# A change to a kernel

A Trainium2 kernel in raw Bass. Each change is traced through the code before it is run; then its result is given, and at the end why.

## The inputs

From the reference program:

~~~python
kernel_name = 'mk_xattn_seq_d2_seqx_r2_c9be3d'
~~~

The reference program's inputs, by name, type and shape:

~~~text
x: float32 [8, 100, 512]
ctx_1024: float32 [8, 722, 512]
L0_xattn_wq: float32 [512, 512]
L0_xattn_bq: float32 [512]
L0_xattn_wk: float32 [512, 512]
L0_xattn_bk: float32 [512]
L0_xattn_wv: float32 [512, 512]
L0_xattn_bv: float32 [512]
L0_xattn_wo: float32 [512, 512]
L0_xattn_bo: float32 [512]
L0_xattn_ln1_g: float32 [512]
L0_xattn_ln1_b: float32 [512]
L0_xattn_ln2_g: float32 [512]
L0_xattn_ln2_b: float32 [512]
L0_xattn_w1: float32 [512, 2048]
L0_xattn_b1: float32 [2048]
L0_xattn_w2: float32 [2048, 512]
L0_xattn_b2: float32 [512]
L1_xattn_Wq: float32 [512, 1024]
L1_xattn_Wk: float32 [512, 1024]
L1_xattn_Wv: float32 [512, 1024]
L1_xattn_Wfc: float32 [1024, 512]
L1_xattn_gamma: float32 [512]
L1_xattn_beta: float32 [512]
~~~

## The kernel

This version passes the check below. Parts that the changes do not touch are left out, as marked.

~~~python
import math
from contextlib import ExitStack
import concourse.bass as bass
from concourse import mybir
P = 128
B, SQ, SK, E = 8, 100, 722, 512
ROWS = B * SQ
ET = E // P
KT = -(-SK // P)
KROWS = [min(P, SK - P * t) for t in range(KT)]
HALF = SK // 2
RT = -(-ROWS // P)
RROWS = [min(P, ROWS - P * t) for t in range(RT)]
QHALF = ROWS // 2
# ... lines 15 to 17 left out
WS = 256.0
NCB = 4
HG = 4
# ... lines 21 to 36 left out
    def sb(self, name, shape, dt=F32):
        return self.stack.enter_context(self.nc.sbuf_tensor(f"{self.name}_{name}", shape, dt))
    def ps(self, name, shape, dt=F32):
        return self.stack.enter_context(self.nc.psum_tensor(f"{self.name}_{name}", shape, dt))
    def sem(self, name):
        self.sems.append(self.nc.alloc_semaphore(f"{self.name}_{name}"))
        return self.sems[-1]
# ... lines 44 to 64 left out
            self.w32 = sc.sb("w32", [P, 2, ET, E])
            self.loaded = [sc.sem(f"w_loaded{i}") for i in range(2)]
            self.hi_made, self.lo_made = sc.sem("w_hi_made"), sc.sem("w_lo_made")
# ... lines 68 to 92 left out
        stats = sc.sb("stats", [P, RT, 6])
        mv = sc.sb("mv", [P, RT, 2])
        rstd = sc.sb("rstd", [P, RT])
        half_power = sc.sb("half_power", [P, 1])
# ... lines 97 to 245 left out
def columns_stage(nc, name, xT, w, m_tiles, func, bias_col, scale, outT, split=()):
    kt = xT.shape[2]
    with Scope(nc, name) as sc:
# ... lines 249 to 253 left out
        uses = [(m, n) for m in range(m_tiles) for n in range(2)]
        side = {3 + 3 * n: n for n in range(len(weight_split.jobs))}
        @blk.tensor
        def _(pe):
            for u, (m, n) in enumerate(uses):
# ... lines 259 to 261 left out
                for k in range(kt):
                    for a, b in PARTS:
                        last = pe.matmul(acc[:, u % 4, :QHALF], w[:, a, k, m * P:(m + 1) * P],
# ... lines 265 to 291 left out
class Slots:
    def __init__(self, layer):
        self.layer = layer
        self.groups = 4 if layer == 0 else 2
        self.n = KT * self.groups
        self.heads = HG * self.groups
        at = [0, 1, 2, 3, 6, 7, 8, 9, 12, 13, 14, 18, 19, 20] if layer == 0 else [0, 0, 1, 1, 2, 2, 3, 3, 4, 6, 7, 8, 10, 11]
        self.proj = [[a for a in range(14) if at[a] == j] for j in range(self.n)]
        self.evac = [(self.proj[j - 1][-1:] if j else []) + self.proj[j][:-1] for j in range(self.n)]
# ... lines 301 to 312 stand in the diff
    def misc(self, prep, proj, scores, outs):
        uses = []
        for j in range(self.n):
            g, t = divmod(j, KT)
            if prep and j in self.ctx:
                uses.append(("ctx", self.ctx[j]))
            if outs and j == self.out_t:
                uses.append(("out", 0))
            if t == MAX_T and (scores if g < self.groups - 1 else proj):
                uses.append(("max", g))
        return uses
# ... lines 324 to 338 stand in the diff
    NG, NH, U = sl.groups, sl.heads, sl.units
    DK = 32 if layer == 0 else 64
    HPT = P // DK
    MR = 96 if layer == 0 else 64
    VC = 2 * DK + 1
    OC = VC if layer == 0 else DK + 1
    NPROJ = 14
    NSTACK = 3 * HPT
    NQ = 1 if layer == 0 else 3
    QM = queries[1].shape[3] // P
# ... lines 349 to 351 left out
    with Scope(nc, f"attn{layer}") as sc:
# ... lines 353 to 376 left out
        pv_sb = late("pv_sb", [P, 2, HG, OC])
        orecip = sc.sb("orecip", [P, 2, HG])
        o32 = late("o32", [P, E])
        oparts = late("oparts", [P, 2, E], F16)
# ... lines 381 to 383 left out
        if layer == 0:
            osum = sc.sb("osum", [P, HG, DK])
            c32 = sc.sb("c32", [P, NCB, E])
            cparts = sc.sb("cparts", [P, 2, 2, E], F16)
            stats = sc.sb("stats", [P, 2, 6])
# ... lines 389 to 395 stand in the diff
            weights = (w_k, w_v, queries[1])
            f32_at = lambda flat, n, size: flat[:, n:n + 2 * size].bitcast(F32)
            as_weight = lambda v: v.rearrange("p (k n) -> p k n", n=E)
            k_room = kstack[0][:, 1].rearrange("p h s -> p (h s)")
            v_room = vflat[:, KT * NH * VC:]
            p_room = probs[:].rearrange("p g a t c -> p (g a t c)")
# ... lines 402 to 427 stand in the diff
            RING = QM
            q_rows = lambda a, m: qT[:, a, m]
# ... lines 430 to 435 left out
        p_max = sc.ps("p_max", [P, 2, 512])
        p_sc = sc.ps("p_sc", [P, 2, 512])
        p_pv = sc.ps("p_pv", [P, 512])
        misc32 = sc.ps("misc", [P, 512])
# ... lines 440 to 454 left out
        if layer == 0:
            c_loaded = [sc.sem(f"c_loaded{i}") for i in range(NCB)]
            c_hi_made, c_lo_made, k_lo_made = (sc.sem(n) for n in ("c_hi_made", "c_lo_made", "k_lo_made"))
# ... lines 458 to 479 stand in the diff
            first = (NSLOT - n) // 2 + 1
            return [divmod(j - first, ET)] if isinstance(s, int) and s == U and first <= j < first + n else []
        def load_next_weights(sp):
            sp.wait_ge(proj_ready, NPROJ * U)
            for i, (src, _hi, _lo) in enumerate(next_weights):
# ... lines 485 to 487 left out
        def prob_lo(eng, u, g, t):
            r = KROWS[t]
            eng.wait_ge(p_hi_made, (u * NG + g) * KT + (t + 1))
            eng.tensor_tensor(probs[:r, g % 2, 1, t, :HG * SQ], p32[:r, t % 3, :], probs[:r, g % 2, 0, t, :HG * SQ],
                              ALU.subtract).then_inc(p_lo_made[t % 2], 1)
        def steps(step):
            for s in range(1 - layer, U + 2):
                step(s, s % 2, s // sl.per, s // sl.per % 2, sl.kind(s))
        @blk.sync
        def _(sp):
# ... lines 498 to 513 stand in the diff
            def store_ctxT(b):
                if b == 0:
                    sp.wait_ge(turn_copied, KT)
                else:
                    sp.wait_ge(misc_freed, sl.misc_count(b - 1, ("ctx", KT - 1)))
# ... lines 519 to 550 left out
            def stack_k(u, par, i):
# ... lines 552 to 555 left out
                tiles = slice(2 * i, 2 * i + 2)
                for j in range(HPT):
                    heads = slice(2 * HPT * i + j, 2 * HPT * (i + 1), HPT)
                    part = lambda a: knat[DK * j:DK * j + DK, tiles, a, :]
                    if layer == 0:
                        for row, a in enumerate((0, 1, 0)):
                            sp.dma_start(kstack[0][DK * row:DK * row + DK, par, heads, :], part(a)).then_inc(stacked[i], 16)
                    else:
                        sp.dma_start(kstack[0][:DK, par, heads, :], part(0)).then_inc(stacked[i], 16)
                        sp.dma_start(kstack[0][DK:, par, heads, :], part(1)).then_inc(stacked[i], 16)
                        sp.dma_start(kstack[1][:DK, par, heads, :], part(0)).then_inc(stacked[i], 16)
            def first_queries(tiles):
                sp.wait_ge(q_lo_made, 2 * tiles.stop)
                for j in range(HPT):
                    heads = slice(HPT * tiles.start + j, HPT * tiles.stop, HPT)
                    for row, a in enumerate((0, 0, 1)):
                        sp.dma_start(qstack[0][DK * row:DK * row + DK, 0, heads, :],
                                     qT[DK * j:DK * j + DK, a, tiles, 0, :SQ]).then_inc(q_first, 16)
            def place_onehot(pars):
                sp.wait_ge(onehot_seeded, HG)
                rows = kstack[-1][MR:MR + 2 * HG]
                for par in pars:
                    for g in range(NG):
                        if par or g:
                            sp.dma_start(rows[:, par, HG * g:HG * g + HG, :], rows[:, 0, 0:HG, :]).then_inc(onehot_placed[par], 16)
            if layer == 0:
                def unit(u, prep):
# ... lines 583 to 593 left out
                    if u + 2 < U:
                        load_ctx_tile(u + 2, 2)
                        load_ctx_tile(u + 2, 3)
# ... lines 597 to 599 left out
                def load_col(dst, src, sem):
                    sp.dma_start(dst[:], src.rearrange("(k p) -> p k", p=P), allow_slow_non_contiguous=True).then_inc(sem, 16)
                def load_x(T):
# ... lines 603 to 618 stand in the diff
                sp.dma_start(bv_row, bv_d.partition_broadcast(P)).then_inc(bv_loaded, 16)
# ... lines 620 to 636 stand in the diff
                place_onehot([1])
            else:
# ... lines 639 to 661 left out
        def _(pe):
# ... lines 663 to 665 left out
            def ctx_transposes(b, t):
# ... lines 667 to 669 left out
                for a in range(2):
                    for k in range(ET):
                        o = (a * ET + k) * P
                        last = pe.transpose(misc16[:, o:o + r], cparts[:r, t % 2, a, k * P:(k + 1) * P], ident16[:r, :r])
                last.then_inc(misc_ready, 1)
            def project(u, par, cpar, a):
                n_use = NPROJ * u + a
                if not (isinstance(u, int) and n_use < 2):
                    pe.wait_ge(proj_freed, NPROJ * u + (a - 1))
                if layer == 0 and a < 2:
                    if u == 0:
                        pe.wait_ge(turn_copied, (3, KT)[a])
                    else:
                        pe.wait_ge(misc_freed, sl.misc_count(u - 1, ("ctx", (2, KT - 1)[a])))
                if layer == 1 and a == 0 and par == 0:
                    pe.wait_ge(ctxT_moved[cpar], 16 * (u // 4 + 1))
                c0 = 0 if layer == 0 else E * par
                bank = p_proj[:, a % 2, :]
                j = 0
                for k in range(ET):
                    for wa, ca in PARTS:
                        flags = dict(start=(j == 0), stop=(j == 3 * ET - 1))
                        if a < 8:
                            m, n = divmod(a, 2)
                            last = pe.matmul(bank[:, :HALF], w_k[:, wa, k, c0 + m * P:c0 + (m + 1) * P],
                                             ctxT[:, cpar, ca, k, n * HALF:(n + 1) * HALF], **flags)
                        else:
                            t = a - 8
                            r = KROWS[t]
                            last = pe.matmul(bank[:r, :], ctxT[:, cpar, ca, k, P * t:P * t + r],
                                             w_v[:, wa, k, c0:c0 + E], **flags)
                        j += 1
                last.then_inc(proj_ready, 1)
            def max_scores(u, par, g, hh):
                n_use = (u * NG + g) * HG + hh
                h = HG * g + hh
                if layer == 0 and u == 0:
                    if hh == 0 and g < 2:
                        pe.wait_ge(q_first, 16 * 3 * HPT * (g + 1))
                elif hh == 0 and g == 0:
                    pe.wait_ge(q_loaded[par], 16 * NQ * (u // 2 if layer == 0 and par == 0 else u // 2 + 1))
                if h % (2 * HPT) == 0:
                    pe.wait_ge(stacked[h // (2 * HPT)], 16 * NSTACK * (u + 1))
                if not (isinstance(u, int) and n_use < 1):
                    pe.wait_ge(max_made, n_use)
                kr = MR if layer == 0 else P
                for n in range(2):
                    last = pe.matmul(p_max[:SQ, n, :HALF], qstack[0][:kr, par, h, :],
                                     kstack[0][:kr, par, h, n * HALF:(n + 1) * HALF], start=True, stop=True)
                last.then_inc(max_ready, 1)
# ... lines 720 to 723 left out
            def scores(s, u, par, g, t):
# ... lines 725 to 734 left out
                for hh in range(HG):
                    h = HG * g + hh
                    out = p_sc[:r, t % 2, hh * SQ:(hh + 1) * SQ]
                    if layer == 0:
                        last = pe.matmul(out, kstack[0][:MR + 2 * HG, par, h, P * t:P * t + r],
                                         qstack[0][:MR + 2 * HG, par, h, :], start=True, stop=True)
                    else:
                        pe.matmul(out, kstack[0][:, par, h, P * t:P * t + r], qstack[0][:, par, h, :], start=True, stop=False)
                        last = pe.matmul(out, kstack[1][:MR + 2 * HG, par, h, P * t:P * t + r],
                                         qstack[1][:MR + 2 * HG, par, h, :], start=False, stop=True)
                last.then_inc(sc_ready, 1)
            def times_v(u, par, g, hh):
# ... lines 747 to 758 left out
                for t in range(KT):
# ... lines 760 to 766 left out
                    else:
                        pe.matmul(p_pv[:, o:o + OC], ph, v[:, :OC], start=first, stop=False)
                        pe.matmul(p_pv[:, o:o + DK], ph, v[:, OC:], start=False, stop=False)
                        last = pe.matmul(p_pv[:, o:o + OC], pl, v[:, :OC], start=False, stop=end)
                if hh == HG - 1:
                    last.then_inc(pv_ready, 1)
            def out_transposes(s):
                pe.wait_ge(o_lo_made, s - 1)
                misc_wait(s, ("out", 0))
                for a in range(2):
                    for k in range(ET):
                        o = (a * ET + k) * P
                        last = pe.transpose(misc16[:, o:o + SQ], oparts[:SQ, a, k * P:(k + 1) * P], ident16[:SQ, :SQ])
# ... lines 780 to 813 left out
            def project_queries(u):
# ... lines 815 to 818 left out
                for k in range(ET):
                    for i, (wa, xa) in enumerate(PARTS):
# ... lines 821 to 835 stand in the diff
                    last = pe.matmul(misc32[:, ET * n + m:ET * n + m + 1], b_sum[:, m * P:(m + 1) * P], ones_mean[:, 0:1],
                                     start=True, stop=True)
                last.then_inc(bias_ready, 1)
            def turn(i):
                pe.wait_ge(*((c_lo_made, i + 1) if i < KT else (x_lo_made, i - KT + 1)))
                if i >= 2:
                    pe.wait_ge(turn_copied, i - 1)
                r = KROWS[i] if i < KT else RROWS[i - KT]
                src = cparts[:, i % 2] if i < KT else x_stage[:, (i - KT) % 2]
                for a in range(2):
                    for k in range(ET):
# ... lines 847 to 881 stand in the diff
                pe.wait_ge(bqs_made, 1)
            for u in range(2 * QM):
                project_queries(u)
                if layer == 0 and 2 <= u:
# ... lines 886 to 895 stand in the diff
        @blk.scalar
        def _(act):
# ... lines 898 to 923 left out
            def ctx_copy(b, t):
                r = KROWS[t]
                act.wait_ge(misc_ready, sl.misc_count(b - 1, ("ctx", t)))
                act.wait_ge(proj_ready, NPROJ * (b - 1))
                if b >= 2:
                    act.wait_ge(ctxT_moved[b % 2], 16 * (b // 2))
                act.copy(ctxT[:, b % 2, :, :, P * t:P * t + r],
                         misc16.rearrange("p (a k s) -> p a k s", a=2, k=ET)[:, :, :, :r]).then_inc(misc_freed, 1)
# ... lines 932 to 962 left out
            def step(s, par, b, cpar, kind):
                prep, proj, has_scores, outs = kind
                for j in range(sl.n):
# ... lines 966 to 968 left out
                        if j > 0:
                            prob_hi(s - 1, *divmod(j - 1, KT))
# ... lines 971 to 977 stand in the diff
                    if outs and j == sl.out_hi_t:
                        out_hi(s)
                    for i, k in next_tiles(s, j):
                        act.wait_ge(next_loaded, 16 * len(next_weights))
                        act.activation(next_weights[i][1][:, k], next_w32[i][:, k], ACT.Identity, scale=WS).then_inc(next_hi_made, 1)
                    if proj:
                        for a in sl.evac[j]:
                            evacuate(s, par, a)
                if has_scores:
# ... lines 987 to 993 stand in the diff
                if T >= 2:
                    act.wait_ge(turned, KT + T - 1)
                act.activation(x_stage[:r, T % 2, 0, :], x32[:r, T], ACT.Identity, scale=x_rstd[:r, T:T + 1]).then_inc(x_hi_made, 1)
            def turn_copy(i):
                r = KROWS[i] if i < KT else RROWS[i - KT]
                dst = ctxT[:, 0, :, :, P * i:P * i + r] if i < KT else queries[0][:, :, :, P * (i - KT):P * (i - KT) + r]
                act.wait_ge(turned, i + 1)
# ... lines 1001 to 1046 left out
        def _(dve):
            def ctx_stats(b, t):
                r = KROWS[t]
                src, sem, count = context_tile(b, t)
                dve.wait_ge(sem, count)
                dve.bn_stats(stats[:r, t % 2, :], src[:r]).then_inc(stats_made, 1)
                dve.drain()
                dve.bn_aggr(mv[:r, t, :], stats[:r, t % 2, :]).then_inc(mv_made, 1)
            def ctx_var(b):
                dve.wait_ge(mv_made, (b + 1) * KT)
                if b >= 1:
                    dve.wait_ge(rstd_made, b)
                dve.tensor_scalar(var[:], mv[:, :, 1], eps, WS * WS, ALU.add, ALU.mult).then_inc(var_made, 1)
            def ctx_lo(b, t):
# ... lines 1061 to 1063 left out
                dve.tensor_tensor(cparts[:r, t % 2, 1, :], src[:r], cparts[:r, t % 2, 0, :], ALU.subtract).then_inc(c_lo_made, 1)
            def ctx_copy(b, t):
                r = KROWS[t]
                dve.wait_ge(misc_ready, sl.misc_count(b - 1, ("ctx", t)))
                dve.wait_ge(proj_ready, NPROJ * (b - 1))
                if b >= 2:
# ... lines 1070 to 1075 stand in the diff
                                         ALU.add, ALU.subtract).then_inc(k_lo_made, 1)
            def take_max(u, g, hh):
                n_use = (u * NG + g) * HG + hh
                dve.wait_ge(max_ready, n_use + 1)
                if hh == 0 and not (isinstance(u, int) and n_use == 0):
                    dve.wait_ge(nm_made, u * NG + g)
                dve.tensor_reduce(nmax[:SQ, hh:hh + 1], p_max[:SQ, :, :HALF], AX.XY, ALU.max, negate=True).then_inc(max_made, 1)
# ... lines 1083 to 1132 left out
            def step(s, par, b, cpar, kind):
                prep, proj, has_scores, outs = kind
                for j in range(sl.n):
# ... lines 1136 to 1165 left out
                    if layer == 0 and prep:
                        if j in sl.c_lo:
                            ctx_lo(s + 1, sl.c_lo[j])
                        for i in sl.stat.get(j, ()):
# ... lines 1170 to 1177 stand in the diff
                        dve.wait_ge(next_hi_made, ET * i + (k + 1))
                        dve.scalar_tensor_tensor(next_weights[i][2][:, k], next_w32[i][:, k], WS, next_weights[i][1][:, k],
                                                 ALU.mult, ALU.subtract)
# ... lines 1181 to 1185 left out
            def split_queries(u):
# ... lines 1187 to 1190 left out
                if layer == 1:
                    dve.tensor_copy(q_rows(0, m)[:, n], p32[:, u % 3, :]).then_inc(q_hi_made, 1)
                dve.wait_ge(q_hi_made, u + 1)
# ... lines 1194 to 1204 stand in the diff
                dve.bn_stats(stats[:r, T % 2, :], x32[:r, T]).then_inc(stats_made, 1)
                dve.drain()
                dve.bn_aggr(x_mv[:r, T, :], stats[:r, T % 2, :]).then_inc(x_mv_made, 1)
            def x_lo(T):
                r = RROWS[T]
                dve.wait_ge(x_hi_made, T + 1)
                dve.scalar_tensor_tensor(x_stage[:r, T % 2, 1, :], x32[:r, T], x_rstd[:r, T:T + 1], x_stage[:r, T % 2, 0, :],
                                         ALU.mult, ALU.subtract).then_inc(x_lo_made, 1)
            dve.tensor_tensor(onehot[MR:MR + 2 * HG, :], ident[MR:MR + 2 * HG, MR:MR + HG],
                              ident[MR:MR + 2 * HG, MR + HG:MR + 2 * HG], ALU.add).then_inc(onehot_made, 1)
# ... lines 1215 to 1220 stand in the diff
            if layer == 1:
                dve.memset(probs[:, :, :, :, HG * SQ:], 0.0)
                dve.memset(vbuf[:, :, :, :, DK:DK + 1], 1.0)
            dve.memset(bias_col[:], score_bias).then_inc(padded, 1)
            dve.wait_ge(onehot_made, 1)
            for hh in range(HG):
                dve.tensor_copy(kstack[-1][MR:MR + 2 * HG, 0, hh, :],
                                onehot[MR:MR + 2 * HG, hh:hh + 1].to_broadcast([2 * HG, SK])).then_inc(onehot_seeded, 1)
# ... lines 1229 to 1248 stand in the diff
                    evacuate(0, 0, a)
                    if a == 1:
                        dve.wait_ge(bias_ready, 1)
                        dve.wait_ge(bk_loaded, 16)
                        dve.scalar_tensor_tensor(kb_col[:], misc32[:, 0:ET], float(E), bk_col[:], ALU.mult, ALU.add).then_inc(kb_made, 1)
                        dve.wait_ge(kb_made, 1)
                    for what, *which in work:
                        if what == "centre":
# ... lines 1257 to 1262 stand in the diff
                            dve.wait_ge(x_mv_made, RT)
                            dve.tensor_scalar(x_var[:], x_mv[:, :, 1], eps, None, ALU.add).then_inc(x_var_made, 1)
                        if what == "x_split":
                            x_lo(*which)
# ... lines 1267 to 1295 stand in the diff
                dve.memset(vbuf[:, 1, :, :, DK:DK + 1], 1.0)
                dve.memset(probs[:, :, :, :, HG * SQ:], 0.0).then_inc(pads_zeroed, 1)
            steps(step)
        @blk.gpsimd
# ... lines 1300 to 1309 stand in the diff
                out = o32[:SQ, cols].rearrange("p (h d) -> p h d", d=DK)
                recip = orecip[:SQ, g % 2, :].rearrange("p (h o) -> p h o", o=1).to_broadcast([SQ, HG, DK])
                pool.wait_ge(recip_made, G + 1)
                if g == 0 and not (isinstance(u, int) and u == 0):
                    pool.wait_ge(o_lo_made, u)
                if layer == 0:
                    pool.tensor_tensor(osum[:SQ], pv_sb[:SQ, g % 2, :, :DK], pv_sb[:SQ, g % 2, :, DK + 1:], ALU.add).then_inc(o_summed, 1)
# ... lines 1317 to 1348 left out
            def column_sum(dst, n, col, sem, count):
                c = done[0]
                pool.tensor_scalar(dst, w32[n][:, 0], col[:, 0:1], None, ALU.mult).then_inc(pool_done, 1)
                for k in range(1, ET):
                    pool.wait_ge(pool_done, c + 2 * k - 1)
                    pool.tensor_scalar(pool_tmp, w32[n][:, k], col[:, k:k + 1], None, ALU.mult).then_inc(pool_done, 1)
                    pool.wait_ge(pool_done, c + 2 * k)
# ... lines 1356 to 1383 stand in the diff
def bass_two_cross_attentions(nc, x, ctx, wq, bq, wk, bk, wv, bv, wo, bo, ln1_g, ln1_b, ln2_g, ln2_b, w1, b1, w2, b2,
                              wq1, wk1, wv1, wfc, gamma, beta, out):
# ... lines 1386 to 1388 left out
    q0_d = nc.dram_tensor("q0_stack", [3 * 32, H, ROWS], F16, kind="Internal").ap()
    q1_d = nc.dram_tensor("q1_parts", [2, H, 64, ROWS], F16, kind="Internal").ap()
    ctxT_d = nc.dram_tensor("ctx_turned", [B, P, 2, ET, SK], F16, kind="Internal").ap()
    rstd_d = nc.dram_tensor("rstd_rows", [B, KT * P], F32, kind="Internal").ap()
# ... lines 1393 to 1401 left out
    with Scope(nc, "kernel") as top:
        ident = top.sb("ident", [P, P])
        ident16 = top.sb("ident16", [P, P], F16)
        ones_mean = top.sb("ones_mean", [P, P])
# ... lines 1406 to 1408 left out
        with Scope(nc, "l0") as l0:
# ... lines 1410 to 1413 left out
            vb_row = l0.sb("vb_row", [P, E])
# ... lines 1415 to 1418 left out
        with Scope(nc, "kv1") as kv1:
# ... lines 1420 to 1422 left out
            with Scope(nc, "mlp") as m:
# ... lines 1424 to 1426 left out
                with Scope(nc, "proj0") as pr:
                    g_row, b_row, bo_row = (pr.sb(n, [P, E]) for n in ("g_row", "b_row", "bo_row"))
                    rows_stage(nc, "rows_wo", ident16, x_rows, w=w_qo, lhs=[x_parts], bias=bo_row, norm=(1e-5, g_row, b_row),
                               keep=x1, xT=x_parts,
                               vectors=[(bo_row, bo), (g_row, ln2_g), (b_row, ln2_b)], late_vectors=[(b2_row, b2), (b1_col, b1)],
                               split=[(src[:, k:k + 2], hi[:, k:k + 2], lo[:, k:k + 2]) for src, hi, lo in part_jobs(columns(w1), w1p)
# ... lines 1433 to 1468 left out
~~~

## The check

Each version is built for the chip and then run in the instruction-level simulator with its race detector on. The run must end, and the outputs must be finite and agree with the reference within bounds. A version can fail by a data race, a semaphore race, a deadlock, NaN or inf, wrong values, a read of memory that it has not written, or a refusal by the build. The simulator fills memory that was never written with NaN and refuses most reads of bytes that still belong to an earlier tile. The race detector takes semaphore waits and drains, with what follows from them, as order. Queue order serves between TensorE's matmuls and transposes, except in the row-tile case below; on another engine it does not order a compute instruction's write after an earlier compute instruction's read, whatever the distance. It also counts as data races, when nothing orders them, two engines on one PSUM bank and 32-partition quadrant, reads included; two matmuls from different row tiles of one tiling mode into one bank and quadrant; and two Pool instructions in which different Q7 cores both read or both write the same 16 partitions, the cores being counted from each operand's start partition. A wait on an engine's compute instruction covers its earlier compute instructions. Most reads of SBUF or PSUM bytes last written under another tensor's name are refused, padding included.

## Change 1, to the kernel above

~~~diff
--- before.py
+++ after.py
@@ -301,12 +301,11 @@
         self.evac[-1] = self.evac[-1] + self.proj[-1][-1:]
         self.k_hi = {3: 0, 5: 1, 9: 2, 11: 3}
         self.k_lo = {4: 0, 6: 1, 10: 2, 12: 3}
-        self.stat = {0: [0], 5: [1], 11: [2, 3], 16: [4, 5]}
-        self.var_t = 17
-        self.c_hi = {0: 0, 1: 1, 6: 2, 7: 3, 16: 4, 17: 5}
-        self.c_lo = {1: 0, 2: 1, 7: 2, 8: 3, 17: 4, 18: 5}
-        self.ctx = {2: 0, 5: 1, 8: 2, 12: 3, 18: 4, 20: 5} if layer == 0 else {}
-        self.by_vector = (1, 5)
+        self.stat = {0: [0], 5: [1], 11: [2], 16: [3, 4], 17: [5]}
+        self.var_t, self.row_t = 17, 20
+        self.c_hi = {0: 0, 4: 1, 6: 2, 10: 3, 16: 4, 17: 5}
+        self.c_lo = {1: 0, 5: 1, 7: 2, 11: 3, 17: 4, 18: 5}
+        self.ctx = {2: 0, 7: 1, 8: 2, 12: 3, 18: 4, 23: 5} if layer == 0 else {}
         self.out_hi_t, self.out_lo_t, self.out_t = (10, 12, 14) if layer == 0 else (7, 8, 9)
         self.units = B if layer == 0 else 2 * B
         self.per = self.units // B
@@ -324,15 +323,10 @@
     def kind(self, s):
         return (s // self.per + 1 < B if isinstance(s, int) else True, s < self.units, 1 <= s <= self.units, s >= 2)
     def misc_count(self, s, use):
-        before = 0
-        if isinstance(s, int):
-            for q in range(s):
-                before += len(self.misc(*self.kind(q)))
-            return before + self.misc(*self.kind(s)).index(use) + 1
-        for q in range(2):
-            before += len(self.misc(*self.kind(q)))
-        steady = self.misc(*self.kind(2))
-        return (s - 2) * len(steady) + (before + steady.index(use) + 1)
+        uses = [self.misc(*self.kind(q)) for q in range(s + 1)]
+        if self.layer == 0:
+            uses[0] = [("ctx", t) for t in range(KT)] + [("max", self.groups - 1)]
+        return sum(len(u) for u in uses[:-1]) + uses[-1].index(use) + 1
 def attention(nc, layer, ctx_d, ctxT_d, q_d, w_k, w_v, kb_col, vb_row, ident, ident16, eps, score_bias, outT,
               next_weights, queries, room=None, opening=None):
     sl = Slots(layer)
@@ -389,7 +383,8 @@
             mv = sc.sb("mv", [P, KT, 2])
             var = sc.sb("var", [P, KT])
             half_power = sc.sb("half_power", [P, RT])
-            rstd = sc.sb("rstd", [P, 2, KT])
+            rstd = sc.sb("rstd", [P, 2, 32])
+            rstd_turned = sc.sb("rstd_turned", [P, 2, 32])
             rrow = sc.sb("rrow", [P, 2, SK])
             kscaled = sc.sb("kscaled", [P, 2, SK])
             x_d, w_d, vectors_d, q_scale, ones_mean, rstd_d = opening
@@ -402,26 +397,27 @@
             x32 = f32_at(k_room, 0, RT * E).rearrange("p (i n) -> p i n", n=E)
             w32 = [as_weight(f32_at(v_room, 0, ET * E)), as_weight(f32_at(ctxT[:, 1].rearrange("p a k s -> p (a k s)"), 0, ET * E)), as_weight(f32_at(k_room, 2 * RT * E, ET * E))]
             x_stage = v_room[:, 2 * ET * E:2 * ET * E + 4 * E].rearrange("p (i a n) -> p i a n", i=2, a=2)
-            first_c = [kscaled[:, i, :E] for i in range(KT - NCB)]
+            first_c = [kscaled[:, i, :E] for i in range(KT - NCB)] + [f32_at(v_room, 2 * E * i, E) for i in range(KT - NCB)]
             gain_mean = o32[:].rearrange("p (k n) -> p k n", n=P)
+            bias_spread = pv_sb[:].rearrange("p i h c -> p (i h c)")[:, :E].rearrange("p (k n) -> p k n", n=P)
             wg = [as_weight(f32_at(p_room, 2 * ET * E * i, ET * E)) for i in range(2)]
             bv_row = f32_at(p_room, 4 * ET * E, E)
-            w_sum, b_sum = pv_sb[:].rearrange("p i h c -> p (i h c)")[:, :E], oparts[:].rearrange("p a n -> p (a n)").bitcast(F32)
+            b_sum = oparts[:].rearrange("p a n -> p (a n)").bitcast(F32)
             pool_tmp = f32_at(qstack[0][:, 1].rearrange("p h s -> p (h s)"), 0, E)
-            g_col, b_col, bk_col, bq_col, bq_scaled = (sc.sb(n, [P, ET]) for n in (
-                "g_col", "b_col", "bk_col", "bq_col", "bq_scaled"))
+            g_col, b_col, bk_col, bq_col, bq_scaled, g_scaled = (sc.sb(n, [P, ET]) for n in (
+                "g_col", "b_col", "bk_col", "bq_col", "bq_scaled", "g_scaled"))
             x_mv, x_var, x_rstd = sc.sb("x_mv", [P, RT, 2]), sc.sb("x_var", [P, RT]), sc.sb("x_rstd", [P, RT])
-            (g_loaded, b_loaded, bk_loaded, bq_loaded, bv_loaded, gain_made, w_summed, mean_ready, w_centred, w_hi_made, w_lo_made,
+            (g_loaded, b_loaded, bk_loaded, bq_loaded, bv_loaded, gain_made, gain_spread, mean_ready, w_centred, w_hi_made, w_lo_made,
              b_summed, bias_ready, biases_scaled, kb_made, vb_made, bqs_made, x_mv_made, x_var_made, x_rstd_made, x_hi_made,
-             x_lo_made, pool_done, pads_zeroed, turned, turn_copied, q_first) = (sc.sem(n) for n in (
-                 "g_loaded", "b_loaded", "bk_loaded", "bq_loaded", "bv_loaded", "gain_made", "w_summed", "mean_ready", "w_centred",
+             x_lo_made, pool_done, pads_zeroed, turned, turn_copied, q_first, rstd_cleared) = (sc.sem(n) for n in (
+                 "g_loaded", "b_loaded", "bk_loaded", "bq_loaded", "bv_loaded", "gain_made", "gain_spread", "mean_ready", "w_centred",
                  "w_hi_made", "w_lo_made", "b_summed", "bias_ready", "biases_scaled", "kb_made", "vb_made", "bqs_made",
                  "x_mv_made", "x_var_made", "x_rstd_made", "x_hi_made", "x_lo_made", "pool_done", "pads_zeroed",
-                 "turned", "turn_copied", "q_first"))
-            first_c_loaded = [sc.sem(f"first_c_loaded{i}") for i in range(KT - NCB)]
+                 "turned", "turn_copied", "q_first", "rstd_cleared"))
+            first_c_loaded = [sc.sem(f"first_c_loaded{i}") for i in range(2 * (KT - NCB))]
             w_loaded = [sc.sem(f"w_loaded{i}") for i in range(3)]
             x_loaded = [sc.sem(f"x_loaded{T}") for T in range(RT)]
-            rstd_stored = sc.sem("rstd_stored")
+            rstd_stored, rstd_turned_made = sc.sem("rstd_stored"), sc.sem("rstd_turned_made")
             rrow_loaded = [sc.sem(f"rrow_loaded{i}") for i in range(2)]
         if layer == 0:
             qT = k_room[:, :2 * ET * ROWS].rearrange("p (a m n r) -> p a m n r", a=2, m=ET, n=2)
@@ -458,22 +454,22 @@
             stats_made, mv_made, var_made, rstd_made = (sc.sem(n) for n in ("stats_made", "mv_made", "var_made", "rstd_made"))
             p_mean = [p_max[:, 0, :], p_max[:, 1, :], p_pv[:]]
             p_turn = p_sc[:].bitcast(F16).rearrange("p i (a k s) -> p i a k s", a=2, k=ET)
-            early = [[("centre", 1, 0), ("centre", 1, 1)], [("centre", 1, 2), ("centre", 1, 3)], [("split", 1, 0), ("split", 1, 1)],
-                     [("split", 1, 2), ("split", 1, 3)], [("x_stats", 4)], [("x_stats", 5), ("x_stats", 6), ("x_var",)],
-                     [("centre", 2, 0), ("x_split", 0)], [("x_split", 1), ("centre", 2, 1)],
-                     [("x_split", 2), ("centre", 2, 2), ("split", 2, 0)], [("x_split", 3), ("centre", 2, 3), ("split", 2, 1)],
-                     [("x_split", 4), ("split", 2, 2), ("x_split", 5)], [("x_split", 6), ("split", 2, 3), ("value_bias",), ("query_bias",)]]
+            early = [[("centre", 1, 0), ("centre", 1, 1)], [("centre", 1, 2), ("centre", 1, 3)], [("split", 1, 0), ("split", 1, 1), ("x_stats", 2)],
+                     [("split", 1, 2), ("split", 1, 3), ("x_stats", 3)], [("x_stats", 4)], [("x_stats", 5), ("x_stats", 6), ("x_var",)],
+                     [("centre", 2, 0), ("centre", 2, 1)], [("centre", 2, 2), ("centre", 2, 3), ("split", 2, 0)],
+                     [("x_split", 0), ("split", 2, 1), ("value_bias",)], [("x_split", 1), ("split", 2, 2), ("c_stats", 0)],
+                     [("x_split", 2), ("x_split", 3), ("split", 2, 3), ("c_stats", 1)], [("x_split", 4), ("x_split", 5), ("x_split", 6), ("query_bias",)]]
             NEARLY = len(early)
         blk = sc.block()
         def ring(b, t):
-            n = b * KT + t
-            if n < NCB:
-                return n
-            return n - (KT - NCB) if n >= KT else None
+            if b < 2:
+                return NCB * b + t if t < NCB else None
+            return b * KT + t - 2 * (KT - NCB)
         def context_tile(b, t):
             n = ring(b, t)
             if n is None:
-                return first_c[t - NCB], first_c_loaded[t - NCB], 16
+                i = (KT - NCB) * b + t - NCB
+                return first_c[i], first_c_loaded[i], 16
             return c32[:, n % NCB, :], c_loaded[n % NCB], 16 * (n // NCB + 1)
         def next_tiles(s, j):
             n = ET * len(next_weights)
@@ -498,16 +494,18 @@
             def load_ctx_tile(b, t):
                 n, r = ring(b, t), KROWS[t]
                 if n is not None and n >= NCB:
-                    used = n - NCB + 1 if n < 2 * NCB else n - NCB + 1 + (KT - NCB)
+                    used = n - NCB + (0 if n < 2 * NCB else KT - NCB if n < 3 * NCB else 2 * (KT - NCB)) + 1
                     sp.wait_ge(c_lo_made, used)
                     sp.wait_ge(stats_made, used)
                 dst, sem, _count = context_tile(b, t)
                 sp.dma_start(dst[:r], ctx_d[b, P * t:P * t + r, :]).then_inc(sem, 16)
             def store_rstd(b):
-                sp.wait_ge(rstd_made, b + 1)
-                sp.dma_start(rstd_d[b].rearrange("(t p) -> p t", p=P), rstd[:, b % 2, :], allow_slow_non_contiguous=True).then_inc(rstd_stored, 16)
+                sp.wait_ge(rstd_turned_made, b + 1)
+                for i in range(P // 32):
+                    sp.dma_start(rstd_d[b].rearrange("(t i p) -> i t p", p=32, i=P // 32)[i],
+                                 rstd_turned[32 * i:32 * i + KT, b % 2, :]).then_inc(rstd_stored, 16)
             def load_rrow(b):
-                sp.wait_ge(rstd_stored, 16 * (b + 1))
+                sp.wait_ge(rstd_stored, 16 * (P // 32) * (b + 1))
                 if b >= 2:
                     sp.wait_ge(proj_freed, NPROJ * (b - 2) + 8)
                 sp.dma_start(rrow[:, b % 2, :], rstd_d[b, :SK].partition_broadcast(P)).then_inc(rrow_loaded[b % 2], 16)
@@ -603,16 +601,18 @@
                     r = RROWS[T]
                     sp.dma_start(x32[:r, T], x_d[P * T:P * T + r, :]).then_inc(x_loaded[T], 16)
                 g_d, b_d, bk_d, bq_d, bv_d = vectors_d
-                load_col(g_col, g_d, g_loaded)
                 for t in range(2):
                     load_ctx_tile(0, t)
-                sp.dma_start(w32[0], w_d[0]).then_inc(w_loaded[0], 16)
+                load_col(g_col, g_d, g_loaded)
                 for t in range(2, KT):
                     load_ctx_tile(0, t)
+                sp.dma_start(w32[0], w_d[0]).then_inc(w_loaded[0], 16)
                 load_col(b_col, b_d, b_loaded)
                 load_col(bk_col, bk_d, bk_loaded)
+                for T in range(2):
+                    load_x(T)
                 sp.dma_start(w32[1], w_d[1]).then_inc(w_loaded[1], 16)
-                for T in range(RT):
+                for T in range(2, RT):
                     load_x(T)
                 sp.dma_start(w32[2], w_d[2]).then_inc(w_loaded[2], 16)
                 load_col(bq_col, bq_d, bq_loaded)
@@ -620,17 +620,19 @@
                 place_onehot([0])
                 store_rstd(0)
                 load_rrow(0)
+                for t in range(NCB):
+                    load_ctx_tile(1, t)
                 store_ctxT(0)
-                for t in range(4):
+                sp.wait_ge(w_centred, ET)
+                sp.wait_ge(b_summed, 1)
+                for t in range(NCB, KT):
                     load_ctx_tile(1, t)
                 for i in range(2):
                     stack_k(0, 0, i)
                 first_queries(slice(0, 1))
-                for t in range(4, KT):
-                    load_ctx_tile(1, t)
-                first_queries(slice(1, QM))
                 store_rstd(1)
                 load_rrow(1)
+                first_queries(slice(1, QM))
                 for m in range(QM):
                     store_queries(m)
                 queries_stored()
@@ -821,15 +823,18 @@
                         last = pe.matmul(p_sc[:, n, :QHALF], w[:, wa, k, m * P:(m + 1) * P],
                                          xT[:, xa, k, n * QHALF:(n + 1) * QHALF], start=(k + i == 0), stop=(k == ET - 1 and i == 2))
                 last.then_inc(q_acc_ready, 1)
-            def first_mean():
+            def weight_mean(n):
                 pe.wait_ge(gain_made, ET)
-                pe.wait_ge(w_loaded[0], 16)
+                pe.wait_ge(w_loaded[n], 16)
                 for k in range(ET):
-                    last = pe.matmul(p_mean[0], gain_mean[:, k, :], w32[0][:, k], start=(k == 0), stop=(k == ET - 1))
+                    last = pe.matmul(p_mean[n], gain_mean[:, k, :], w32[n][:, k], start=(k == 0), stop=(k == ET - 1))
                 last.then_inc(mean_ready, 1)
-            def weight_mean(n):
-                pe.wait_ge(w_summed, n)
-                pe.matmul(p_mean[n], ones_mean[:], w_sum, start=True, stop=True).then_inc(mean_ready, 1)
+            def value_bias():
+                pe.wait_ge(gain_spread, ET)
+                pe.wait_ge(w_centred, 2 * ET)
+                for k in range(ET):
+                    last = pe.matmul(p_max[:, 0, :], bias_spread[:, k, :], w32[1][:, k], start=(k == 0), stop=(k == ET - 1))
+                last.then_inc(bias_ready, 1)
             def bias_col_sum(i, n):
                 pe.wait_ge(b_summed, i + 1)
                 for m in range(ET):
@@ -847,35 +852,29 @@
                         last = pe.transpose(p_turn[:, i % 2, a, k, :r], src[:r, a, k * P:(k + 1) * P], ident16[:r, :r])
                 last.then_inc(turned, 1)
             if layer == 0:
-                for i in range(2):
+                for i in range(4):
                     turn(i)
-                first_mean()
-                for i in range(2, KT):
+                weight_mean(0)
+                for i in range(4, KT):
                     turn(i)
+                weight_mean(1)
+                weight_mean(2)
                 pe.wait_ge(w_lo_made, ET)
                 project(0, 0, 0, 0)
                 project(0, 0, 0, 1)
                 bias_col_sum(0, 0)
-                weight_mean(1)
-                for a in range(2, 6):
+                for a in range(2, 8):
                     project(0, 0, 0, a)
-                weight_mean(2)
-                for a in range(6, 8):
-                    project(0, 0, 0, a)
-                pe.wait_ge(b_summed, 2)
-                pe.wait_ge(w_centred, 2 * ET)
-                pe.matmul(p_max[:, 0, :], ones_mean[:], b_sum, start=True, stop=True).then_inc(bias_ready, 1)
+                value_bias()
                 pe.wait_ge(w_lo_made, 2 * ET)
                 project(0, 0, 0, 8)
+                project(0, 0, 0, 9)
                 turn(KT)
-                project(0, 0, 0, 9)
+                project(0, 0, 0, 10)
                 turn(KT + 1)
-                turn(KT + 2)
-                project(0, 0, 0, 10)
-                turn(KT + 3)
-                bias_col_sum(2, 1)
+                bias_col_sum(1, 1)
                 project(0, 0, 0, 11)
-                for i in range(KT + 4, KT + RT):
+                for i in range(KT + 2, KT + RT):
                     turn(i)
                 pe.wait_ge(turn_copied, KT + RT)
                 pe.wait_ge(w_lo_made, 3 * ET)
@@ -886,10 +885,11 @@
                     ctx_transposes(1, u - 2)
             pe.wait_ge(q_made, 2 * QM)
             if layer == 0:
-                for a in range(NEARLY, NPROJ):
+                pe.wait_ge(vb_made, 1)
+                for hh, a in enumerate(range(NEARLY, NPROJ)):
                     project(0, 0, 0, a)
-                pe.wait_ge(vb_made, 1)
-                for hh in range(HG):
+                    max_scores(0, 0, 0, hh)
+                for hh in range(NPROJ - NEARLY, HG):
                     max_scores(0, 0, 0, hh)
                 max_transposes(0, 1, NG - 1)
             steps(step)
@@ -971,7 +971,7 @@
                     if layer == 0 and prep:
                         if j in sl.c_hi:
                             ctx_hi(b + 1, sl.c_hi[j])
-                        if j in sl.ctx and sl.ctx[j] not in sl.by_vector:
+                        if j in sl.ctx:
                             ctx_copy(b + 1, sl.ctx[j])
                     if layer == 0 and proj and j in sl.k_hi:
                         k_hi(s, sl.k_hi[j])
@@ -987,7 +987,7 @@
                     prob_hi(s - 1, NG - 1, KT - 1)
             def weight_hi(n, k):
                 act.wait_ge(w_centred, ET * n + (k + 1))
-                act.activation(weights[n][:, 0, k], wg[n % 2][:, k], ACT.Identity, scale=WS).then_inc(w_hi_made, 1)
+                act.copy(weights[n][:, 0, k], wg[n % 2][:, k]).then_inc(w_hi_made, 1)
             def x_hi(T):
                 r = RROWS[T]
                 act.wait_ge(x_rstd_made, 1)
@@ -1070,6 +1070,11 @@
                     dve.wait_ge(ctxT_moved[b % 2], 16 * (b // 2))
                 dve.tensor_copy(ctxT[:, b % 2, :, :, P * t:P * t + r],
                          misc16.rearrange("p (a k s) -> p a k s", a=2, k=ET)[:, :, :, :r]).then_inc(misc_freed, 1)
+            def turn_rstd(b):
+                dve.wait_ge(rstd_made, b + 1)
+                if b >= 2:
+                    dve.wait_ge(rstd_stored, 16 * (P // 32) * (b - 1))
+                dve.transpose(rstd_turned[:, b % 2, :], rstd[:, b % 2, :]).then_inc(rstd_turned_made, 1)
             def k_lo(u, m):
                 dve.wait_ge(k_hi_made, 4 * u + (m + 1))
                 dve.scalar_tensor_tensor(knat[:, m, 1, :], kscaled[:, m % 2, :], kb_col[:, m:m + 1], knat[:, m, 0, :],
@@ -1170,8 +1175,8 @@
                             ctx_stats(s + 1, i)
                         if j == sl.var_t:
                             ctx_var(s + 1)
-                        if j in sl.ctx and sl.ctx[j] in sl.by_vector:
-                            ctx_copy(s + 1, sl.ctx[j])
+                        if j == sl.row_t:
+                            turn_rstd(s + 1)
                     if layer == 0 and proj and j in sl.k_lo:
                         k_lo(s, sl.k_lo[j])
                     for i, k in next_tiles(s, j):
@@ -1194,11 +1199,10 @@
                 dve.tensor_tensor(q_rows(1, m)[:, n], p32[:, u % 3, :], q_rows(0, m)[:, n], ALU.subtract).then_inc(q_lo_made, 1)
             def centre(n, k):
                 dve.wait_ge(mean_ready, n + 1)
-                dve.scalar_tensor_tensor(wg[n % 2][:, k], w32[n][:, k], g_col[:, k:k + 1], p_mean[n], ALU.mult, ALU.subtract).then_inc(w_centred, 1)
+                dve.scalar_tensor_tensor(wg[n % 2][:, k], w32[n][:, k], g_scaled[:, k:k + 1], p_mean[n], ALU.mult, ALU.subtract).then_inc(w_centred, 1)
             def weight_lo(n, k):
                 dve.wait_ge(w_hi_made, ET * n + (k + 1))
-                dve.scalar_tensor_tensor(weights[n][:, 1, k], wg[n % 2][:, k], WS, weights[n][:, 0, k],
-                                         ALU.mult, ALU.subtract).then_inc(w_lo_made, 1)
+                dve.tensor_tensor(weights[n][:, 1, k], wg[n % 2][:, k], weights[n][:, 0, k], ALU.subtract).then_inc(w_lo_made, 1)
             def x_stats(T):
                 r = RROWS[T]
                 dve.wait_ge(x_loaded[T], 16)
@@ -1215,6 +1219,7 @@
             dve.memset(nmax_parts[:], 0.0)
             if layer == 0:
                 dve.memset(mv[:], 1.0)
+                dve.memset(rstd[:], 1.0).then_inc(rstd_cleared, 1)
                 dve.memset(x_mv[:], 1.0)
                 dve.memset(half_power[:], -0.5)
                 dve.memset(vbuf[:, 0, :, :, DK:DK + 1], 1.0)
@@ -1229,20 +1234,20 @@
             dve.wait_ge(padded, 1)
             if layer == 0:
                 dve.wait_ge(g_loaded, 16)
+                dve.tensor_scalar(g_scaled[:], g_col[:], WS, None, ALU.mult)
                 for k in range(ET):
-                    dve.tensor_scalar(gain_mean[:, k, :], ones_mean[:], g_col[:, k:k + 1], None, ALU.mult).then_inc(gain_made, 1)
+                    dve.tensor_scalar(gain_mean[:, k, :], ones_mean[:], g_col[:, k:k + 1], WS, ALU.mult, ALU.mult).then_inc(gain_made, 1)
                 for t in range(KT):
                     ctx_stats(0, t)
                     ctx_lo(0, t)
                 ctx_var(0)
+                for T in range(2):
+                    x_stats(T)
+                turn_rstd(0)
                 for k in range(ET):
                     centre(0, k)
-                for T in range(2):
-                    x_stats(T)
                 for k in range(ET):
                     weight_lo(0, k)
-                for T in range(2, 4):
-                    x_stats(T)
                 dve.wait_ge(bq_loaded, 16)
                 dve.tensor_scalar(bq_scaled[:], bq_col[:], q_scale, None, ALU.mult).then_inc(biases_scaled, 1)
                 for a, work in enumerate(early):
@@ -1257,6 +1262,8 @@
                             centre(*which)
                         if what == "split":
                             weight_lo(*which)
+                        if what == "c_stats":
+                            ctx_stats(1, *which)
                         if what == "x_stats":
                             x_stats(*which)
                         if what == "x_var":
@@ -1267,29 +1274,31 @@
                         if what == "value_bias":
                             dve.wait_ge(bias_ready, 2)
                             dve.wait_ge(bv_loaded, 16)
-                            dve.scalar_tensor_tensor(vb_row[:], p_max[:, 0, :], float(E), bv_row, ALU.mult, ALU.add).then_inc(vb_made, 1)
+                            dve.tensor_tensor(vb_row[:], p_max[:, 0, :], bv_row, ALU.add).then_inc(vb_made, 1)
                         if what == "query_bias":
                             dve.wait_ge(bias_ready, 3)
                             dve.scalar_tensor_tensor(queries[2][:], misc32[:, ET:2 * ET], E * q_scale, bq_scaled[:],
                                                      ALU.mult, ALU.add).then_inc(bqs_made, 1)
                     if a % 2 and a < 8:
                         k_lo(0, a // 2)
-                for t in range(4):
-                    ctx_stats(1, t)
             for u in range(2 * QM):
                 if layer == 0 and u >= 2:
                     ctx_copy(1, u - 2)
                 split_queries(u)
                 if layer == 0:
+                    if u < 4:
+                        ctx_stats(1, u + 2)
+                    if u == 4:
+                        ctx_var(1)
                     if u < KT:
                         ctx_lo(1, u)
-                    else:
-                        ctx_stats(1, u - 2)
+                    if u == KT:
+                        turn_rstd(1)
             if layer == 0:
-                ctx_var(1)
-                for a in range(NEARLY, NPROJ):
+                for hh, a in enumerate(range(NEARLY, NPROJ)):
                     evacuate(0, 0, a)
-                for hh in range(HG):
+                    take_max(0, 0, hh)
+                for hh in range(NPROJ - NEARLY, HG):
                     take_max(0, 0, hh)
                 split_max(0, 0, 0, None)
                 place_max(0, ("max", NG - 1), 0, 0)
@@ -1300,10 +1309,12 @@
         def _(pool):
             def ctx_rstd(b):
                 pool.wait_ge(var_made, b + 1)
+                if b == 0:
+                    pool.wait_ge(rstd_cleared, 1)
                 if b >= 2:
                     pool.wait_ge(proj_freed, NPROJ * (b - 1))
-                    pool.wait_ge(rstd_stored, 16 * (b - 1))
-                pool.tensor_tensor(rstd[:, b % 2, :], var[:], half_power[:, :KT], ALU.pow).then_inc(rstd_made, 1)
+                    pool.wait_ge(rstd_turned_made, b - 1)
+                pool.tensor_tensor(rstd[:, b % 2, :KT], var[:], half_power[:, :KT], ALU.pow).then_inc(rstd_made, 1)
             def normalise(u, g):
                 G = u * NG + g
                 cols = slice(g * HG * DK, (g + 1) * HG * DK)
@@ -1356,28 +1367,22 @@
                     pool.tensor_tensor(dst, dst, pool_tmp, ALU.add).then_inc(sem if k == ET - 1 else pool_done, 1)
                 pool.wait_ge(sem, count)
                 done[0] = c + 2 * ET - 2
-            def weight_sum(n):
-                pool.wait_ge(w_loaded[n], 16)
-                pool.wait_ge(g_loaded, 16)
-                if n == 2:
-                    pool.wait_ge(mean_ready, 2)
-                column_sum(w_sum, n, g_col, w_summed, n)
             def bias_sum(i, n):
                 pool.wait_ge(w_loaded[n], 16)
                 pool.wait_ge(b_loaded, 16)
                 if i >= 1:
-                    pool.wait_ge(bias_ready, i)
+                    pool.wait_ge(bias_ready, 1)
                 column_sum(b_sum, n, b_col, b_summed, i + 1)
             if layer == 0:
                 done = [0]
+                pool.wait_ge(b_loaded, 16)
+                for k in range(ET):
+                    pool.tensor_scalar(bias_spread[:, k, :], ones_mean[:], b_col[:, k:k + 1], float(E), ALU.mult, ALU.mult).then_inc(gain_spread, 1)
+                ctx_rstd(0)
                 bias_sum(0, 0)
-                ctx_rstd(0)
-                weight_sum(1)
-                weight_sum(2)
-                bias_sum(1, 1)
                 pool.wait_ge(x_var_made, 1)
                 pool.tensor_tensor(x_rstd[:], x_var[:], half_power[:], ALU.pow).then_inc(x_rstd_made, 1)
-                bias_sum(2, 2)
+                bias_sum(1, 2)
                 ctx_rstd(1)
                 pool.wait_ge(vb_made, 1)
             steps(step)
~~~

### Trace

1. Hunks in order.
   - Slots: `stat`, `c_hi`, `c_lo` and `ctx` are rescheduled, `row_t` is added and `by_vector` goes.
   - `misc_count` is rewritten.
   - `rstd` widens to 32 columns and `rstd_turned` is new.
   - `first_c` gains two tiles in `v_room`; `bias_spread` sits in `pv_sb`; `g_scaled` and new semaphores appear.
   - `early` is reordered; `ring` and `context_tile` take a second opening batch.
   - SP: `used`, `store_rstd`, `load_rrow` and the opening order.
   - PE: three means, `value_bias`, the order of turns, and max scores mixed with projections.
   - ACT: all ctx copies in the steady steps; `weight_hi` becomes a copy.
   - DVE: `turn_rstd`, weights scaled by WS, moved stats.
   - Pool: `bias_spread`, shorter sums, the `rstd` waits.

2. Does the new ring recycle correctly? For b=0, n=0..3; for b=1, n=4..7; for b=2, n starts at 8.
   - n=4 needs 1 (tile 0,0).
   - n=8 needs 8-4+2+1=7, which is tile (1,0).
   - n=12 needs 13, which is tile (2,0).
   - The `c_lo_made` counts agree at every trip.

   `c_loaded` reaches 16*(n//4+1), which also agrees. Tiles (0,4), (0,5), (1,4), (1,5) take `first_c` 0 to 3 with one semaphore each.

3. Does `stats_made` protect those slots? `x_stats` increments the same semaphore seven times, all before `("c_stats", 0)`. From n=8 on, `wait_ge(stats_made, used)` is therefore met seven stats early.
   - For n=8..11 `c_lo_made` does the work, since `ctx_stats(1,t)` precedes `ctx_lo(1,t)` on DVE.
   - In steady steps tile 1 has `c_lo` before `stat` within j=5, tile 2 has 7 before 11, and tile 3 has 11 before 16.
   - The passing code already had 2 before 5, and 7 and 8 before 11, so a different SP wait must order those loads there.

   Tile 3's stat moves from 11 to 16, past `k_lo` at 12. Whether the load of (u+2,1) follows `store_rstd(u+1)`, which would cover it, or only `stack_k`, is in the left-out body of `unit`. This remains an open risk.

4. Are the `v_room` tiles safe? `first_c[2]` and `[3]` span f16 elements 0..2047, inside `w32[0]` (0..4095) and below `x_stage` at 4096. Readers of `w32[0]` are PE's mean, DVE's `centre(0,k)` and Pool's `bias_sum(0,0)`. SP waits `w_centred` ET, which follows the mean through `mean_ready`, and `b_summed` 1. The later memset of `vbuf[:, 1]` comes after DVE's `ctx_copy(1,5)`. That waits on `misc_ready`, which PE raises after waiting for the `ctx_lo` results. Both sides are ordered.

5. Is the transposed rstd right? The Trainium skill's Vector page says the DVE transpose works on independent 32×32 blocks. Partition 32i+t, column p of `rstd_turned` then holds the rstd of row 128t+32i+p. The view `(t i p) -> i t p` stores exactly that from partitions 32i..32i+5. Columns 6..31 are memset to 1.0, and Pool's first write waits `rstd_cleared`.

   Reuse: `turn_rstd(2)` waits for 64 on `rstd_stored`, the four stores of b=0. `load_rrow(b)` waits for the full 64*(b+1) before SP issues the next stores, so increments do not mix. Pool's b=2 write waits `rstd_turned_made` 1, and its proj_freed wait stays.

6. `g_scaled` has no increment. The four `gain_made` increments follow it on DVE, PE waits for them, and `centre` waits `mean_ready`. A wait on a later instruction covers the earlier one, so the pointer scalar is not stale. The scale is consistent: `gain_mean` and `g_scaled` both carry WS, while `weight_hi` and `weight_lo` drop it.

7. `value_bias`: `bias_spread` is 512 of `pv_sb`'s 2*4*65=520 columns, and PE waits `gain_spread` ET. `ones_mean` times E times b gives sum(w*b), so dropping `float(E)` on DVE is right.

   PSUM: `p_max` bank 0 was read by `centre(0)`; `w_centred` 2*ET covers it. DVE's read waits `bias_ready` 2, and PE waits `vb_made` before `max_scores`. `bias_ready` runs 1, 2, 3 in PE order.

8. `b_sum` now has two uses. Pool's second sum waits `bias_ready` 1, raised after `bias_col_sum(0,0)` read it. PE's second column sum waits `b_summed` 2. The misc bank was read by DVE for `kb_col` at a=1; PE's later projections wait `proj_freed` beyond that, so bank sharing is ordered.

9. Stats buffers: `x_stats(6)` and `ctx_stats(1,0)` both use parity 0. Between them `x_var` waits `x_mv_made` RT, covering the aggregate. Elsewhere the drain in the intervening call orders reuse. `mv` is rewritten only after `turn_rstd` waited `rstd_made`, which follows `ctx_var`'s read.

10. Opening progress. DVE at a=6 and 7 centres weight 2; `weight_mean(2)` runs before any projection, so `mean_ready` 3 comes.
    - At a=8: project 8 needs `w_lo_made` 8, done at a=2 and 3. `bias_ready` 2 precedes it.
    - PE turn(6) needs `x_lo_made` 1 from a=8, after project 9.
    - turn(7) needs a=9, after project 10; project 11 precedes turn(8), fed by a=10.
    - `x_split` 4..6 at a=11 need turns 8 to 10, which follow.

    No cycle appears between PE and DVE. ACT's order of `x_hi` and `weight_hi` is in left-out lines: if `x_hi(2)` came before `weight_hi(2,0)`, `split 2,0` would stall. Nothing printed shows that.

11. PE tail: project 12, max 0, project 13, max 1 against DVE evacuate 12, take 0, evacuate 13, take 1. These pair up. `q_first` 192 comes from `first_queries(0:1)`, which SP issues before `store_rstd(1)`, so no cycle forms.

12. `misc_count`: the opening runs six ctx transposes and then max 3, giving 1..7, exactly `uses[0]`. In steady steps ctx 5 sits at j=23, the last trip. `cparts` parity: c_hi 2 at 6 follows ctx 0 at 2; c_hi 3 at 10 follows ctx 1 at 7; c_hi 4 at 16 follows ctx 2 at 8; c_hi 1 at 4 of the next step follows ctx 5 at 23. The sequence keeps moving.

13. Weighing: every printed chain closes. The riskiest new access is the load over `w32[0]`, closed by `sp.wait_ge(w_centred, ET)` with `sp.wait_ge(b_summed, 1)`. The remaining doubt is tile 3's stat at j=16 against the reload of its slot, a possible data race hanging on unprinted SP order, with ACT's opening order behind it. The forecast is a pass, held loosely.

Verdict before the run: it passes the check (chance of passing: 56 in 100).

### Result

The version failed with a semaphore race.

~~~text
SemaphoreRace: SP (I-188) increments semaphore 128:attn0_q_first from 192 to 208 and is not ordered after PE (I-1112)'s wait for it >= 192, which can be met by SP (I-168) (incremented it to 16), SP (I-169) (incremented it to 32), SP (I-170) (incremented it to 48), SP (I-171) (incremented it to 64), SP (I-172) (incremented it to 80), SP (I-173) (incremented it to 96), SP (I-174) (incremented it to 112), SP (I-175) (incremented it to 128), SP (I-176) (incremented it to 144), SP (I-177) (incremented it to 160), SP (I-178) (incremented it to 176), SP (I-179) (incremented it to 192) and also by SP (I-169) (incremented it to 32), SP (I-170) (incremented it to 48), SP (I-171) (incremented it to 64), SP (I-172) (incremented it to 80), SP (I-173) (incremented it to 96), SP (I-174) (incremented it to 112), SP (I-175) (incremented it to 128), SP (I-176) (incremented it to 144), SP (I-177) (incremen
~~~

## Trying a fix

`first_queries(slice(0, 1))` issues 12 DMAs, I-168 to I-179, raising `q_first` to 192; PE's I-1112, in `max_scores(0, 0, 0, 0)`, waits for 192. I-188 is the first DMA of `first_queries(slice(1, QM))`. The message is cut, but its second list omits I-168, so a later increment can stand in for an unfinished one. Before the change, the load of tile (1,4) came between the calls, and `ctx_stats(1, 4)` waited for it before `split_queries(7)` raised `q_lo_made` to 8; that likely supplied the order. The change moves this load ahead of both calls. The wait on the six-partition `rstd_turned` stores likely covers too few DMA engines. SP must see 192 before adding more; waiting there keeps the new order. `rstd_stored` already has such a wait in `load_rrow`.

~~~diff
--- before.py
+++ after.py
@@ -633,4 +633,5 @@
                 store_rstd(1)
                 load_rrow(1)
+                sp.wait_ge(q_first, 16 * 3 * HPT)
                 first_queries(slice(1, QM))
                 for m in range(QM):
~~~

SP's wait for 192 puts all later `q_first` increments after the twelve that PE counts, so I-1112 can no longer be met by I-188. The twelve DMAs are already issued and need nothing further from SP, so no deadlock follows; the total stays 384. The remaining risk is a fault hidden behind this one: the `stats_made` wait is met seven counts early, and tile 3's stat now comes at trip 16. Chance of passing: 77 in 100.

The patched version failed with a data race.

~~~text
RaceCondition: Single-core race (core 0)
READ(attn0_c32) without proper synchronization with prior op WRITE(attn0_c32) that updates attn0_c_loaded3 to 64, but this READ only waited on attn0_c_loaded3 >= 48. The prior op is SDMA packets on HWDGE queue of SP (qSPDynamicHW) engines 0,1,2,3,4,5,6,7,8,9,10,11,12,13,14,15 (#158 on engine 0).
Prior Instruction I-294 :  SP DMACopy wait:S[attn0_stats_made]>=16 out=[dt.float32@attn0_c32_set+1536:[[2048, 128], [1, 512]]] in=[dt.float32@in_ctx_1024_dram_set+1174528:[[512, 128], [1, 512]]] queue=qSPDynamicHW mode=Copy oob_is_err=True cce_op=AluOpType.bypass single_packet=False ant_dge_precooked=True  update:S[attn0_c_loaded3]+=16
Current Instruction I-8050 : DVE BNStats wait:S[attn0_c_loaded3]>=48 out=[dt.float32@attn0_stats_set+6:[[12, 128], [1, 6]]] in=[dt.float32@attn0_c32_set+1536:[[2048, 128], [1, 512]]]  update:S[attn0_stats_made]++1
~~~

### A second try, on top of the first

The run gets past the `q_first` race; a fault that it hid now shows, the one left open in steps 3 and 13. I-294 loads tile (3,1), n=15, into slot 3, which holds tile (2,3), n=11, still to be read by I-8050. `used` is 15-4+4+1 = 16, hence `stats_made`>=16. But that semaphore also counts seven `x_stats`, all ahead of `ctx_stats(1, 0)`, so tile (2,3)'s stat is count 6+7+6+4 = 23. `c_lo` of tile 3 comes at trip 11 and covers nothing later; the change moved its stat from trip 11 to 16, past `k_lo` at 12, which likely ordered the load before. Adding RT where `used` exceeds KT makes the wait exact for every slot and keeps the new schedule.

~~~diff
--- before.py
+++ after.py
@@ -497,5 +497,5 @@
                     used = n - NCB + (0 if n < 2 * NCB else KT - NCB if n < 3 * NCB else 2 * (KT - NCB)) + 1
                     sp.wait_ge(c_lo_made, used)
-                    sp.wait_ge(stats_made, used)
+                    sp.wait_ge(stats_made, used + (RT if used > KT else 0))
                 dst, sem, _count = context_tile(b, t)
                 sp.dma_start(dst[:r], ctx_d[b, P * t:P * t + r, :]).then_inc(sem, 16)
~~~

For n=4 to 7 `used` stays 1 to 4, before any `x_stats`; n=8 waits for 14, n=12 for 20 and n=15 for 23, each the stat of the tile in that slot. Every load then follows its slot's last read. The risk is that SP, now held until trip 16, keeps back something DVE needs earlier; `k_lo` ends at 12 and the next `turn_rstd` is at 20, so a deadlock looks unlikely. Chance of passing: 80 in 100.

The patched version passed the check.

The run confirms the two waits together on this check; it was not run on a chip. The patch cures both faults: the twelve DMAs must land before another raises `q_first`, and `stats_made` counts the right stat. The `stats_made` hunk was not tested alone. That `k_lo` ordered the reload before rests on left-out SP lines.

## Why change 1 failed

The deciding rule is that, where a wait counts DMA increments, an increment outside the wait's count must come after that wait or after the increments counted. The Trainium skill's DMA page supports it for the chip: DMAs in flight on one semaphore fill each other's counts, so PE could read stale `qstack` (not run).

By inference, the load of tile (1,4) gave that order before the change. The four `rstd_turned` stores that now come between the batches do not: each has six rows, which by the same page go over six engines, while a 32-partition query DMA goes over sixteen.

The second fault has its own rule: a wait for a tile's count must include every other increment of that semaphore that comes earlier, unless something else already orders the tile's last use. The passing version had the same undercount, so there something else must have ordered the reload; the move of tile 3's stat to trip 16 left it uncovered.

The trace in hindsight. Step 11 went wrong: "`q_first` 192 comes from `first_queries(0:1)`, which SP issues before `store_rstd(1)`, so no cycle forms." No cycle does form, but 192 can also be reached with the help of I-188. The step asked only whether 192 can be reached, and took issue order for the identity of the increments. Asking which 12 of 13 DMAs could give 192 would have shown the race. Step 5 asked this kind of question of `rstd_stored`, but no step asked it of `q_first`. Step 13's "every printed chain closes" is false for the same reason.

Step 3 rightly saw that seven `x_stats` increments inflate `stats_made`, and that the move of tile 3's stat past `k_lo` put its slot at risk. It left this open because the order inside `unit` is not printed. The second run reported that race, so the doubt deserved more weight than the forecast of a pass gave it. The patched version makes the count exact, whatever that order is.

To carry over. When a change moves DMAs or waits around a semaphore that several DMAs or engines raise, check for each threshold that every increment beyond it is ordered after that wait or after the increments that the wait counts. Reaching the count is not enough. Where other work raises the same semaphore first, add its increments to the threshold, or show that another wait orders the same use.
